# A change to a kernel

A Trainium2 kernel in raw Bass. Each change is traced through the code before it is run; then its result is given, and at the end why.

## The inputs

From the reference program:

~~~python
kernel_name = 'mk_gnn_ffn_d1_gnn_r32_2986a3'
~~~

The reference program's inputs, by name, type and shape:

~~~text
x: float32 [10000, 768]
src: int32 [10000]
dst: int32 [10000]
L0_gnn_W1: float32 [768, 2048]
L0_gnn_a1_src: float32 [4, 512]
L0_gnn_a1_dst: float32 [4, 512]
L0_gnn_b1: float32 [2048]
L0_gnn_W2: float32 [2048, 768]
L0_gnn_a2_src: float32 [1, 768]
L0_gnn_a2_dst: float32 [1, 768]
L0_gnn_b2: float32 [768]
L0_ffn_w_fc: float32 [96, 768]
L0_ffn_b_fc: float32 [96]
L0_ffn_w_proj: float32 [768, 96]
L0_ffn_b_proj: float32 [768]
L0_ffn_alpha_e: float32 [3]
L0_ffn_alpha_r: float32 [3]
~~~

## The kernel

This version passes the check below. Parts that the changes do not touch are left out, as marked.

~~~python
from contextlib import ExitStack
import numpy as np
import concourse.bass as bass
from concourse import mybir
ALU = mybir.AluOpType
ACT = mybir.ActivationFunctionType
AX = mybir.AxisListType
F32 = mybir.dt.float32
F16 = mybir.dt.float16
I32 = mybir.dt.int32
N = 10000
E = 10000
D = 768
HEADS, HID = 4, 512
DH = HEADS * HID
F = 96
DC = D // 128
KC = DH // 128
EP, EC = 128, 79
FULL, TAIL = E // EC, E % EC
SN = 500
NS = N // SN
TN = 125
NT = SN // TN
WN = 50
NW = N // WN
# ... lines 27 to 33 stand in the diff
OE = 128
# ... lines 35 to 38 left out
        self.count, self.step = N // nodes, nodes // WN
LAYER1 = Plan(WN, WE, NW + 1)
LAYER2 = Plan(OT, OE, 2 * (NW + 1))
TABLE = LAYER2.chunks + LAYER2.count + 1
FAR = 1.0e6
LOW = -1.0e30
SX = 2.0 ** 11
SA = 2.0 ** 14
W2C = D + 4
W2 = D + 2
EPS = 1e-5
class Chain:
    def __init__(self, eng, sem, base=0):
        self.eng, self.sem, self.base, self.n = eng, sem, base, 0
    def put(self, ins):
        self.n += 1
        return ins.then_inc(self.sem, 1)
    def wait(self):
        self.eng.wait_ge(self.sem, self.base + self.n)
    def link(self, ins):
        self.put(ins)
        self.wait()
class Mem:
    def __init__(self, nc, ctx, tag):
        self.nc, self.ctx, self.tag, self.sems = nc, ctx, tag, []
        ctx.callback(self.free_semaphores)
    def free_semaphores(self):
        self.nc.clear_and_free_semaphores(self.sems)
        self.nc.all_engine_barrier()
    def sb(self, name, shape, dt=F32):
        return self.ctx.enter_context(self.nc.sbuf_tensor(f"{self.tag}_{name}", shape, dt))
    def ps(self, name, shape, dt=F32):
        return self.ctx.enter_context(self.nc.psum_tensor(f"{self.tag}_{name}", shape, dt))
    def sem(self, name):
        self.sems.append(self.nc.alloc_semaphore(f"{self.tag}_{name}"))
        return self.sems[-1]
def row_parts(rows):
    cut = rows // 16 * 16
    return [(0, cut), (cut, rows)] if rows % 16 else [(0, rows)]
def persistent(nc, ctx, c):
    c.ident = ctx.enter_context(nc.sbuf_tensor("ident", [128, 128], F32))
    c.ones = ctx.enter_context(nc.sbuf_tensor("ones", [128, 128], F32))
    c.table = ctx.enter_context(nc.sbuf_tensor("table", [1, TABLE], I32))
def layer_weights(nc, ctx, c):
    c.b1 = ctx.enter_context(nc.sbuf_tensor("b1c", [128, KC], F32))
    c.b1s = ctx.enter_context(nc.sbuf_tensor("b1s", [128, KC], F32))
    c.scale = ctx.enter_context(nc.sbuf_tensor("scale", [128, 16], F32))
    c.w1h, c.w1l = (ctx.enter_context(nc.sbuf_tensor(n, [128, DC, DH], F16)) for n in ("w1h", "w1l"))
    c.w2h, c.w2l = (ctx.enter_context(nc.sbuf_tensor(n, [128, KC, W2C], F16)) for n in ("w2h", "w2l"))
def stage_constants(nc, c):
    with ExitStack() as ctx:
# ... lines 90 to 93 left out
        def _(pool):
            nc.gpsimd.memset(c.ident[:], 0.0).then_inc(zeroed, 1)
            nc.gpsimd.memset(c.ones[:], 1.0).then_inc(done, 1)
            pool.wait_ge(zeroed, 1)
            nc.gpsimd.affine_select(out=c.ident[:], in_=c.ident[:], compare_op=ALU.not_equal, fill=1.0, base=0,
                                    pattern=[[-1, 128]], channel_multiplier=1).then_inc(done, 1)
# ... lines 100 to 137 stand in the diff
            with eng.Fori(1, NJ - 1) as j:
# ... lines 139 to 142 left out
        def within(s, lo=0, hi=NS):
            return lo <= s < hi if isinstance(s, int) else True
        @block.sync
        def _(sp):
            def hold(sem, value):
                sp.wait_ge(sem, value)
# ... lines 149 to 208 stand in the diff
                    q.put(nc.vector.bn_aggr(mv[:, b, t], stats[:, t].rearrange("p a b -> p (a b)")))
                q.wait()
                nc.vector.tensor_scalar(ve[:, b], mv[:, b, :, 1], EPS, None, ALU.add).then_inc(var_ready, 1)
            def refine(u, b):
                q = Chain(dve, chain, PER * u + 3 * NT)
                dve.wait_ge(pow_ready, u + 1)
# ... lines 215 to 250 stand in the diff
                dve.wait_ge(w1_in[k], 16)
                for side, a in ((0, asrc), (1, adst)):
                    for h in range(HEADS):
                        cols = slice(h * HID, h * HID + HID)
                        at = side * HEADS + h
                        if ch.n >= 2:
                            dve.wait_ge(v_chain, ch.n - 1)
# ... lines 258 to 329 stand in the diff
        self.nc, self.c, self.io, self.dst, self.loaded = nc, c, io, dst, loaded
        self.raw = m.sb("wraw", [128, KC * W2C])
# ... lines 332 to 338 left out
        self.edges, self.before = m.sb("edges", [EP, NW // 8, EC]), m.sb("before", [EP, NW])
# ... lines 340 to 343 left out
        self.pm, self.pb = m.ps("pm", [4, 128]), m.ps("pb", [128, 4])
        self.pw = m.ps("pw", [1, NW])
        self.b_in, self.w1_in, self.w2_in, self.a_in = (m.sem(n) for n in ("b_in", "w1_in", "w2_in", "a_in"))
# ... lines 347 to 350 left out
        self.scale_ready, self.hi, self.lo = m.sem("scale_ready"), m.sem("hi"), m.sem("lo")
# ... lines 352 to 367 left out
        step = n // self.PIECES
        hi, lo = (flat(c.w1h), flat(c.w1l)) if which == 0 else (flat(c.w2h), flat(c.w2l))
# ... lines 370 to 373 left out
        for which in range(2):
# ... lines 375 to 388 left out
        ch = Chain(dve, self.steps)
# ... lines 390 to 392 left out
        part = NW // 8
# ... lines 394 to 440 left out
        for i, hi, lo, raw in self.parts(0):
# ... lines 442 to 456 left out
        for i, hi, lo, raw in self.parts(1):
# ... lines 458 to 465 left out
LOWS = 128
HIGHS = -(-N // LOWS)
BF16 = mybir.dt.bfloat16
class Match:
    SIDES = (("src", 1, 4), ("dst", 2, 3))
    def __init__(self, nc, c, m, table, src, dst, gsrc, gdst):
        self.nc, self.c, self.table = nc, c, table
# ... lines 473 to 488 left out
        self.rows = [m.ps(f"rows{b}", [EP, 512]) for b in range(2)]
# ... lines 490 to 536 left out
        for i, (side, at, n) in enumerate(self.items):
# ... lines 538 to 570 left out
    def tensor(self, pe):
# ... lines 572 to 593 left out
        for i, (side, at, n) in enumerate(self.items):
            if i >= 2:
                pe.wait_ge(self.apart_ready, i - 1)
            for k in range(n):
                ins = pe.matmul(self.spread[i % 2][:, k], self.pick[:, at + k:at + k + 1].broadcast_to([EC, LOWS]),
# ... lines 599 to 603 left out
def stage_softmax(nc, c, io, table, rec, heads, extra=None, matched=False, tag="sm"):
    H = heads
    with ExitStack() as ctx:
# ... lines 607 to 613 stand in the diff
        raw, l, ls = (m.sb(n, [EP, H, EC]) for n in ("raw", "l", "ls"))
# ... lines 615 to 622 left out
        loaded, init = m.sem("loaded"), m.sem("init")
        got_src, got_dst = m.sem("got_src"), m.sem("got_dst")
        chain, edge_ready, turned, carry_ready, back = (m.sem(n) for n in ("chain", "edge_ready", "turned",
                                                                         "carry_ready", "back"))
        shifted, exps, record_ready, stored = (m.sem(n) for n in ("shifted", "exps", "record_ready", "stored"))
# ... lines 628 to 669 left out
        def _(dve):
# ... lines 671 to 742 left out
            nc.vector.memset(raw[:], 0.0).then_inc(shifted, 1)
            dve.wait_ge(exps, 2)
            scan(a, cont, ex, ALU.mult, ALU.add, 0.0, False)
            scan(b, pen_l, a, ALU.add, ALU.max, LOW, True)
# ... lines 747 to 752 stand in the diff
            for h in range(H):
                ch.put(nc.vector.tensor_tensor(record[:, :, 4 + h], exs[:, h], first[:], ALU.mult))
            ch.wait()
            nc.vector.memset(raw[:], 0.0).then_inc(record_ready, 1)
# ... lines 757 to 766 left out
        def _(pe):
# ... lines 768 to 771 left out
            for n in range(4):
                pe.wait_ge(edge_ready, n + 1)
                pe.transpose(pe_t[0:H, 0, 0:EP], edge[:, 0], c.ident[0:EP, 0:EP])
                pe.transpose(pe_t[0:H, 1, 0:EP], edge[:, 1], c.ident[0:EP, 0:EP]).then_inc(turned, 1)
# ... lines 776 to 783 stand in the diff
    return range(at, at + 2) if 0 <= at < WPS else range(0)
# ... lines 785 to 796 left out
def windows_with_extras(eng, c, plan, first, count, chunk, any_of_them=None):
# ... lines 798 to 809 left out
    for half in range(2):
        sp.dma_start(slots[XE * half:XE * half + XE, :], rec[bass.ds(start, XE), :]).then_inc(sem, 16)
def extra_slot_math(nc, ch, plan, slots, rel, far, off, idx, idx_ready, w, heads):
# ... lines 813 to 816 left out
    nc.vector.tensor_tensor(idx[nodes, :], slots[nodes, 9:10], far[nodes, :], ALU.add).then_inc(idx_ready, 1)
    ch.put(nc.vector.tensor_copy(w[edges, :], slots[edges, 0:heads]))
    ch.link(nc.vector.tensor_scalar(w[nodes, :], slots[nodes, 4:4 + heads], slots[nodes, 8:9], None, ALU.subtract))
def stage_layers(nc, c, io, dr):
    with ExitStack() as ctx:
# ... lines 822 to 828 stand in the diff
        is_edge, is_self = m.sb("is_edge", [128, 1]), m.sb("is_self", [128, 1])
# ... lines 830 to 834 left out
        near = m.sb("near", [128, 2, WN], F16)
# ... lines 836 to 842 stand in the diff
        xw, xwh, xwl = m.sb("xw", [128, HEADS]), m.sb("xwh", [128, HEADS], F16), m.sb("xwl", [128, HEADS], F16)
# ... lines 844 to 846 left out
        (init, posed, slots_in, idx_ready, mask_ready, looked, a_ready, z_done, zh_ready, zl_ready, p1_done, ex_ready,
         y_ready, g_ready, gh_ready, gl_ready, tile_done, h2a, h2b, chain, setup, held, paused,
         xslots_free, xslots_in, xidx_ready, xgathered, xa_ready, xz_done, xz_added, xchain) = (m.sem(n) for n in (
             "init", "posed", "slots_in", "idx_ready", "mask_ready", "looked", "a_ready", "z_done", "zh_ready", "zl_ready",
             "p1_done", "ex_ready", "y_ready", "g_ready", "gh_ready", "gl_ready", "tile_done", "h2a", "h2b", "chain",
# ... lines 852 to 858 stand in the diff
            return tile[:, 2 * k:2 * k + 2, :, WN * i:WN * i + WN].rearrange("p k h n -> p (k h) n")
        @block.sync
        def _(sp):
            def load_slots(q, first):
                if not first:
# ... lines 864 to 869 stand in the diff
                load_extra_slots(nc, sp, c, LAYER1, dr.rec1, xslots, xslots_in, w, k)
            def body(s, first, last):
# ... lines 872 to 874 left out
                sp.dma_start(dr.x1[strip, :], io["x"][strip, :]).then_inc(x_copied, 16)
                for t in range(NT):
                    sp.wait_ge(h2a, NT * s + t + 1)
# ... lines 878 to 886 stand in the diff
            sp.wait_ge(init, 3)
            load_slots(0, True)
            windows_with_extras(sp, c, LAYER1, 0, WPS, extra_chunk)
            body(0, True, False)
# ... lines 891 to 898 stand in the diff
            nc.gpsimd.iota(posi[:], pattern=[[1, 128]], base=-WE, channel_multiplier=0).then_inc(posed, 1)
            nc.gpsimd.iota(idx[:, 0:1], pattern=[[0, 1]], base=-WE, channel_multiplier=1).then_inc(posed, 1)
            def hold(sem, value):
                pool.wait_ge(sem, value)
                pool.sem_inc(held, 1)
            pool.wait_ge(posed, 2)
            def gather(q, first):
                hold(idx_ready, q + 1)
# ... lines 907 to 917 stand in the diff
            with pool.Fori(1, NS) as q:
                gather(q, False)
                windows_with_extras(pool, c, LAYER1, WPS * q, WPS, extra_chunk)
# ... lines 921 to 927 stand in the diff
# ... lines 928 to 936 left out
            for i in range(WPS):
# ... lines 938 to 940 left out
                for h in range(HEADS):
                    ch.put(nc.vector.tensor_copy(slots[:, i, h:h + 1], is_self[:]))
# ... lines 943 to 951 stand in the diff
                qc.put(nc.vector.tensor_tensor(rel[:], slots[:, :, 9], woff[:], ALU.add))
                qc.link(nc.vector.tensor_tensor(own[:], slots[:, :, 10], wself[:], ALU.add))
                qc.put(nc.vector.tensor_scalar(woff[:], woff[:], step_off[:, 0:1], None, ALU.add))
                qc.put(nc.vector.tensor_scalar(wself[:], wself[:], step_self[:, 0:1], None, ALU.add))
# ... lines 956 to 961 stand in the diff
                nc.vector.tensor_scalar(mask[:, i % 2], pos[:], rel[:, i:i + 1], None, ALU.is_equal).then_inc(mask_ready, 1)
            def weights(qc, q):
# ... lines 964 to 984 left out
            def extra_chunk(i, w, k):
                xc = Chain(dve, xchain, XPER * k)
                dve.wait_ge(xslots_in, 32 * k + 32)
                extra_slot_math(nc, xc, LAYER1, xslots, xrel, xfar, xoff[:, bass.ds(i, 1)], xidx, xidx_ready, xw, HEADS)
                xc.put(nc.vector.tensor_scalar(near[:, 0], pos[:, WE:], xrel[:, 0:1], None, ALU.is_equal))
# ... lines 990 to 996 stand in the diff
                nc.vector.tensor_tensor(al[:, 0], m_, of(xwl), ALU.mult).then_inc(xa_ready, 1)
                dve.wait_ge(xz_done, k + 1)
                for j in range(3):
# ... lines 1000 to 1002 left out
                    part, total = as_window(ex[:, 0]), as_window(y[:, 0])
# ... lines 1004 to 1016 left out
            def elu_low(s, k):
                dve.wait_ge(gh_ready, KC * s + k + 1)
                nc.vector.tensor_tensor(gl[:, k, 0:SN], y[:, k % 2], gh[:, k, 0:SN], ALU.subtract).then_inc(gl_ready, 1)
            def body(s, first, last):
# ... lines 1021 to 1026 stand in the diff
                        elu_low(s, k - 1)
# ... lines 1028 to 1031 left out
                    if k == ROWS_CHUNK + 1:
                        qc.wait()
                    for i in masks_beside(k):
# ... lines 1035 to 1058 stand in the diff
                assert last or qc.n == per, qc.n
            qc = Chain(dve, setup, ch.n)
            slot_math(qc, 0, True)
            qc.wait()
            for i in range(WPS):
                window_mask(0, i, True)
# ... lines 1065 to 1071 stand in the diff
            assert qc.n == per, qc.n
# ... lines 1073 to 1079 left out
        def _(act):
            def high_parts(q, i):
                for k in range(3):
# ... lines 1083 to 1088 stand in the diff
                    if not (first and k < 2):
# ... lines 1090 to 1093 left out
                    nc.scalar.activation(y[:, k % 2], p, ACT.Identity, bias=c.b1s[:, k:k + 1], scale=c.scale[:, 9:10])\
# ... lines 1095 to 1103 stand in the diff
                nc.scalar.activation(gh[:, k, 0:SN], y[:, k % 2], ACT.Copy).then_inc(gh_ready, 1)
# ... lines 1105 to 1111 stand in the diff
                body(s, False, False)
            body(NS - 1, False, True)
        @block.tensor
        def _(pe):
            pe.wait_ge(init, 2)
            def look_up(q, i):
                pe.wait_ge(mask_ready, WPS * q + i + 1)
# ... lines 1119 to 1131 stand in the diff
                        pe.wait_ge(zl_ready, 3 * (WPS * q + i - 1) + k + 1)
                    for d in (2 * k, 2 * k + 1):
# ... lines 1134 to 1140 stand in the diff
                ins.then_inc(xz_done, 1)
# ... lines 1142 to 1201 left out
        slots, rows, acc = m.sb("slots", [128, REC]), m.sb("rows", [128, D]), m.sb("acc", [OT, D])
        rel, far, idx, w_ = m.sb("rel", [128, 1]), m.sb("far", [128, 1]), m.sb("idx", [128, 1], I32), m.sb("w", [128, 1])
        offi, off = m.sb("offi", [128, NO], I32), m.sb("off", [128, NO])
        posi, pos, att = m.sb("posi", [128, 128], I32), m.sb("pos", [128, 128]), m.sb("att", [128, 128])
        pa, pb = m.ps("pa", [128, 512]), m.ps("pb", [128, D - 512])
# ... lines 1207 to 1269 left out
GT = 10
# ... lines 1271 to 1276 left out
ROWS_AT, LOOKS_AT, WEIGHTS_AT, REST_AT = 3, 4, 7, 9
# ... lines 1278 to 1295 left out
        xt = m.sb("xt", [128, 2, DC, OT])
        rows = m.sb("rows", [OE, GT, D])
        slots = m.sb("slots", [OE, GT, REC])
        rel, far, woff, rel_now, w_now = (m.sb(n, [OE, GT]) for n in ("rel", "far", "woff", "rel_now", "w_now"))
# ... lines 1300 to 1305 left out
        stats, mv = m.sb("stats", [OT, 2, 2, 6]), m.sb("mv", [OT, 2, 2])
        ve, nm, rough, sq, rstd, shift = (m.sb(n, [OT, 2]) for n in ("ve", "nm", "rough", "sq", "rstd", "shift"))
# ... lines 1308 to 1324 left out
        gathered = [m.sem(f"gathered{b}") for b in range(GT)]
# ... lines 1326 to 1396 left out
            def hold(sem, value):
                pool.wait_ge(sem, value)
                pool.sem_inc(held, 1)
# ... lines 1400 to 1647 left out
def build(nc, ins, out):
# ... lines 1649 to 1662 stand in the diff
            stage_layers(nc, c, io, dr)
        stage_softmax(nc, c, io, dr.logit2, dr.rec2, 1, matched=True, tag="sm2")
        stage_extra_rows(nc, c, io, dr)
        stage_output(nc, c, io, dr)
def kernel(**inputs):
# ... lines 1668 to 1670 left out
    arrays, ins = {}, {}
    for name, value in inputs.items():
        a = np.ascontiguousarray(value)
        arrays[f"in_{name}_dram"] = a
        ins[name] = nc.dram_tensor(f"in_{name}_dram", a.shape, mybir.dt.from_np(a.dtype), kind="ExternalInput").ap()
# ... lines 1676 to 1679 left out
~~~

## The check

Each version is built for the chip and then run in the instruction-level simulator with its race detector on. The run must end, and the outputs must be finite and agree with the reference within bounds. A version can fail by a data race, a semaphore race, a deadlock, NaN or inf, wrong values, a read of memory that it has not written, or a refusal by the build. The simulator fills memory that was never written with NaN and refuses most reads of bytes that still belong to an earlier tile.

## Change 1, to the kernel above

~~~diff
--- before.py
+++ after.py
@@ -27,7 +27,7 @@
 WPS = SN // WN
 WE = 128 - WN
 XE = 64
-REC = 12
+REC = 16
 MAX_CHUNKS = E // XE + 1
 PAD = 128
 OT = 100
@@ -100,38 +100,33 @@
             pool.wait_ge(done, 2)
 NB = 4
 NJ = NS // NB
-POOL_LOWS = (1, 3)
-def stage_normalise(nc, c, io, dr):
+TW1 = 2 * HEADS + 2
+def stage_logits(nc, c, io, dr):
     with ExitStack() as ctx:
-        m = Mem(nc, ctx, "nrm")
+        m = Mem(nc, ctx, "lgt")
         w1 = m.sb("w1", [128, DC, DH])
         asrc, adst = m.sb("asrc", [128, DH]), m.sb("adst", [128, DH])
         junk = m.sb("junk", [128, 2, HID])
-        v1 = m.sb("v1", [128, DC, 2 * HEADS])
-        xb = m.sb("xb", [TN, NB, NT, D])
-        parts = m.sb("parts", [TN, NB, NT, 2, D], F16)
-        stats = m.sb("stats", [TN, NT, 2, 6])
-        mv = m.sb("mv", [TN, NB, NT, 2])
+        v1, vsum = m.sb("v1", [128, DC, 2 * HEADS]), m.sb("vsum", [TN, 2 * HEADS])
+        x = m.sb("x", [TN, NB, NT, D])
+        stats, mv = m.sb("stats", [TN, NT, 2, 6]), m.sb("mv", [TN, NB, NT, 2])
         ve, rough, rstd = (m.sb(n, [TN, NB, NT]) for n in ("ve", "rough", "rstd"))
         sq, spare, power = m.sb("sq", [TN, NT]), m.sb("spare", [1, 1]), m.sb("power", [TN, NT])
         xt = m.sb("xt", [128, 2, DC, 128])
-        logit = m.sb("logit", [TN, NB, NT, 2 * HEADS])
+        shift = m.sb("shift", [TN, NT, 2 * HEADS])
+        table = m.sb("table", [TN, NB, NT, TW1])
         pt = [m.ps(f"pt{i}", [128, 2, 512]) for i in range(2)]
-        pl = [m.ps(f"pl{i}", [2 * HEADS, NT, 128]) for i in range(2)]
-        pb = [m.ps(f"pb{i}", [TN, NT, 2 * HEADS]) for i in range(2)]
-        turned_logits = m.sb("turned_logits", [2 * HEADS, 2, NT, 128])
-        weights, v_chain, init, held = m.sem("weights"), m.sem("v_chain"), m.sem("init"), m.sem("held")
-        xin, stored, logits_out = ([m.sem(f"{n}{b}") for b in range(NB)] for n in ("xin", "stored", "logits_out"))
-        held_pe, w1_in = m.sem("held_pe"), [m.sem(f"w1_in{k}") for k in range(DC)]
-        chain, var_ready, pow_ready = m.sem("chain"), m.sem("var_ready"), m.sem("pow_ready")
-        xs_ready, hi_ready, lo_ready, pool_lo_ready = (m.sem(n) for n in ("xs_ready", "hi_ready", "lo_ready", "pool_lo_ready"))
-        turned, xt_ready, logits_done, row_ready, turned_back, logit_ready = (m.sem(n) for n in (
-            "turned", "xt_ready", "logits_done", "row_ready", "turned_back", "logit_ready"))
+        pd = [m.ps(f"pd{i}", [TN, NT, 2 * HEADS]) for i in range(2)]
+        pv = m.ps("pv", [TN, 2 * HEADS])
+        weights, v_chain, vsum_done, vsum_ready, init = (m.sem(n) for n in ("weights", "v_chain", "vsum_done", "vsum_ready", "init"))
+        w1_in = [m.sem(f"w1_in{k}") for k in range(DC)]
+        xin, stored = ([m.sem(f"{n}{b}") for b in range(NB)] for n in ("xin", "stored"))
+        held, chain, var_ready, pow_ready, rstd_ready = (m.sem(n) for n in ("held", "chain", "var_ready", "pow_ready", "rstd_ready"))
+        turned, xt_ready, dots_done, table_chain, table_ready = (m.sem(n) for n in (
+            "turned", "xt_ready", "dots_done", "table_chain", "table_ready"))
         block = ctx.enter_context(nc.Block())
         x_rows = io["x"].rearrange("(s p t) d -> s p t d", p=TN, t=NT)
-        t_rows = dr.parts.rearrange("(s p t) d -> s p (t d)", p=TN, t=NT)
-        l_rows = dr.logit1.rearrange("(s p t) d -> s p (t d)", p=TN, t=NT)
-        VECTOR_LOWS = [t for t in range(NT) if t not in POOL_LOWS]
+        t_rows = dr.logit1.rearrange("(s p t) w -> s p (t w)", p=TN, t=NT)
         def rounds(eng, step):
             for b in range(NB):
                 step(b, b, 0)
@@ -149,60 +144,52 @@
                 sp.sem_inc(held, 1)
             def load(s, b):
                 for lo, hi in row_parts(TN):
-                    sp.dma_start(xb[lo:hi, b], x_rows[s, lo:hi]).then_inc(xin[b], 16)
-            def store_logits(s, b):
-                hold(logit_ready, s + 1)
+                    sp.dma_start(x[lo:hi, b], x_rows[s, lo:hi]).then_inc(xin[b], 16)
+            def store(s, b):
+                hold(table_ready, s + 1)
                 for lo, hi in row_parts(TN):
-                    sp.dma_start(l_rows[s, lo:hi], logit[lo:hi, b].rearrange("p t k -> p (t k)")).then_inc(logits_out[b], 16)
+                    sp.dma_start(t_rows[s, lo:hi], table[lo:hi, b].rearrange("p t w -> p (t w)")).then_inc(stored[b], 16)
             def step(s, b, j):
-                hold(hi_ready, NT * s + NT)
-                hold(lo_ready, len(VECTOR_LOWS) * (s + 1))
-                hold(pool_lo_ready, len(POOL_LOWS) * (s + 1))
-                for lo, hi in row_parts(TN):
-                    sp.dma_start(t_rows[s, lo:hi], parts[lo:hi, b].rearrange("p t k d -> p (t k d)")).then_inc(stored[b], 16)
                 if within(s + NB):
                     hold(turned, NT * s + NT)
+                    hold(var_ready, s + 1)
                     load(s + NB, b)
                 if within(s - 2):
-                    store_logits(s - 2, (b - 2) % NB)
-            load(0, 0)
+                    store(s - 2, (b - 2) % NB)
             for tile, src in ((asrc, "a1_src"), (adst, "a1_dst")):
                 sp.dma_start(tile[:], io[src].rearrange("(a h) d -> a (h d)", a=1).broadcast_to([128, DH])).then_inc(weights, 16)
             for k in range(DC):
                 sp.dma_start(w1[:, k], io["W1"][128 * k:128 * k + 128, :]).then_inc(w1_in[k], 16)
-            for b in range(1, NB):
+            for b in range(NB):
                 load(b, b)
             rounds(sp, step)
-            store_logits(NS - 2, NB - 2)
-            store_logits(NS - 1, NB - 1)
+            store(NS - 2, NB - 2)
+            store(NS - 1, NB - 1)
             for b in range(NB):
                 sp.wait_ge(stored[b], 32 * NJ)
-                sp.wait_ge(logits_out[b], 32 * NJ)
         @block.gpsimd
         def _(pool):
             nc.gpsimd.memset(power[:], -0.5).then_inc(init, 1)
             pool.wait_ge(init, 2)
             def rough_rstd(u, b):
                 pool.wait_ge(var_ready, u + 1)
+                if within(u, NB):
+                    pool.wait_ge(rstd_ready, u + 1 - NB)
                 nc.gpsimd.tensor_tensor(rough[:, b], ve[:, b], power[:], ALU.pow).then_inc(pow_ready, 1)
             def step(s, b, j):
-                for t in POOL_LOWS:
-                    pool.wait_ge(hi_ready, NT * s + t + 1)
-                    nc.gpsimd.tensor_tensor(parts[:, b, t, 1], xb[:, b, t], parts[:, b, t, 0], ALU.subtract)\
-                        .then_inc(pool_lo_ready, 1)
                 if within(s + 1):
                     rough_rstd(s + 1, (b + 1) % NB)
             rough_rstd(0, 0)
             rounds(pool, step)
         @block.vector
         def _(dve):
-            PER = 2 * NT + NT + 4
+            PER = 2 * NT + NT + 3
             def statistics(u, b, j):
                 q = Chain(dve, chain, PER * u)
                 dve.wait_ge(xin[b], 32 * (j + 1))
                 for t in range(NT):
                     for half in range(2):
-                        q.put(nc.vector.bn_stats(stats[:, t, half], xb[:, b, t, half * (D // 2):(half + 1) * (D // 2)]))
+                        q.put(nc.vector.bn_stats(stats[:, t, half], x[:, b, t, half * (D // 2):(half + 1) * (D // 2)]))
                 q.wait()
                 nc.vector.memset(spare[:], 0.0)
                 for t in range(NT):
@@ -215,36 +202,31 @@
                 q.link(nc.vector.tensor_tensor(sq[:], rough[:, b], rough[:, b], ALU.mult))
                 q.link(nc.vector.tensor_tensor(sq[:], sq[:], ve[:, b], ALU.mult))
                 q.link(nc.vector.tensor_scalar(sq[:], sq[:], -0.5 * SX, 1.5 * SX, ALU.mult, ALU.add))
-                q.link(nc.vector.tensor_tensor(rstd[:, b], rough[:, b], sq[:], ALU.mult))
-            def copy_logits(s, b, j):
-                dve.wait_ge(turned_back, s + 1)
+                nc.vector.tensor_tensor(rstd[:, b], rough[:, b], sq[:], ALU.mult).then_inc(rstd_ready, 1)
+            def finish(s, b, j):
+                q = Chain(dve, table_chain, 2 * s)
+                dve.wait_ge(rstd_ready, s + 1)
                 if within(s, NB):
-                    dve.wait_ge(logits_out[b], 32 * j)
-                nc.vector.tensor_copy(logit[:, b], pb[b % 2][:]).then_inc(logit_ready, 1)
-            def copy_rows(s, b):
-                dve.wait_ge(logits_done, NT * s + NT)
-                if within(s, 2):
-                    dve.wait_ge(turned_back, s - 1)
-                nc.vector.tensor_scalar(turned_logits[:, b % 2, :, 0:TN], pl[b % 2][:, :, 0:TN], 1.0 / SX, None, ALU.mult)\
-                    .then_inc(row_ready, 1)
+                    dve.wait_ge(stored[b], 32 * j)
+                q.put(nc.vector.tensor_tensor(shift[:], mv[:, b, :, 0:1].broadcast_to([TN, NT, 2 * HEADS]),
+                                              vsum[:].rearrange("p (a h) -> p a h", a=1).broadcast_to([TN, NT, 2 * HEADS]),
+                                              ALU.mult))
+                nc.vector.tensor_copy(table[:, b, :, 2 * HEADS], mv[:, b, :, 0])
+                nc.vector.tensor_copy(table[:, b, :, 2 * HEADS + 1], rstd[:, b])
+                q.wait()
+                dve.wait_ge(dots_done, NT * s + NT)
+                q.link(nc.vector.tensor_tensor(shift[:], pd[b % 2][:], shift[:], ALU.subtract))
+                nc.vector.scalar_tensor_tensor(out=table[:, b, :, 0:2 * HEADS], in0=shift[:], scalar=1.0 / SX,
+                                               in1=rstd[:, b].rearrange("p (t a) -> p t a", a=1).broadcast_to([TN, NT, 2 * HEADS]),
+                                               op0=ALU.mult, op1=ALU.mult).then_inc(table_ready, 1)
             def step(s, b, j):
-                for t in range(NT):
-                    nc.vector.tensor_scalar(xb[:, b, t], xb[:, b, t], mv[:, b, t, 0:1], rstd[:, b, t:t + 1], ALU.subtract,
-                                            ALU.mult).then_inc(xs_ready, 1)
                 if within(s + 1):
                     statistics(s + 1, (b + 1) % NB, j + (b + 1) // NB)
-                for t in VECTOR_LOWS:
-                    dve.wait_ge(hi_ready, NT * s + t + 1)
-                    nc.vector.tensor_tensor(parts[:, b, t, 1], xb[:, b, t], parts[:, b, t, 0], ALU.subtract).then_inc(lo_ready, 1)
                 if within(s - 1):
-                    copy_rows(s - 1, (b - 1) % NB)
+                    finish(s - 1, (b - 1) % NB, j - (b < 1))
                 if within(s + 1):
                     refine(s + 1, (b + 1) % NB)
-                if within(s - 2):
-                    copy_logits(s - 2, (b - 2) % NB, j - (b < 2))
             nc.vector.memset(xt[:], 0.0).then_inc(init, 1)
-            statistics(0, 0, 0)
-            refine(0, 0)
             ch = Chain(dve, v_chain)
             dve.wait_ge(weights, 32)
             for k in range(DC):
@@ -258,72 +240,58 @@
                         ch.put(nc.vector.tensor_tensor_reduce(
                             out=junk[:, ch.n % 2], in0=w1[:, k, cols], in1=a[:, cols], scale=1.0, scalar=0.0,
                             op0=ALU.mult, op1=ALU.add, accum_out=v1[:, k, at:at + 1]))
+            dve.wait_ge(vsum_done, 1)
+            nc.vector.tensor_copy(vsum[:], pv[:]).then_inc(vsum_ready, 1)
+            statistics(0, 0, 0)
+            refine(0, 0)
+            dve.wait_ge(vsum_ready, 1)
             rounds(dve, step)
-            copy_rows(NS - 1, NB - 1)
-            copy_logits(NS - 2, NB - 2, NJ - 1)
-            copy_logits(NS - 1, NB - 1, NJ - 1)
+            finish(NS - 1, NB - 1, NJ - 1)
         @block.scalar
         def _(act):
-            def step(s, b, j):
-                for t in range(NT):
-                    act.wait_ge(xs_ready, NT * s + t + 1)
-                    if t == 0 and within(s, NB):
-                        act.wait_ge(stored[b], 32 * j)
-                    nc.scalar.activation(parts[:, b, t, 0], xb[:, b, t], ACT.Copy).then_inc(hi_ready, 1)
-                    if t:
-                        copy_turned(s, t - 1)
-                    elif within(s, 1):
-                        copy_turned(s - 1, NT - 1)
             def copy_turned(s, t):
                 act.wait_ge(turned, NT * s + t + 1)
                 if within(s, 1) or t >= 2:
-                    act.wait_ge(logits_done, NT * s + t - 1)
+                    act.wait_ge(dots_done, NT * s + t - 1)
                 nc.scalar.activation(xt[:, t % 2, :, 0:TN].rearrange("p (g c) n -> p g c n", g=2),
                                      pt[t % 2][:, :, 0:3 * 128].rearrange("p g (c n) -> p g c n", n=128)[:, :, :, 0:TN],
                                      ACT.Copy).then_inc(xt_ready, 1)
+            def step(s, b, j):
+                for t in range(NT):
+                    copy_turned(s, t)
             act.wait_ge(init, 2)
             rounds(act, step)
-            copy_turned(NS - 1, NT - 1)
         @block.tensor
         def _(pe):
-            def turn(s, b, t):
-                pe.wait_ge(xs_ready, NT * s + t + 1)
+            def turn(s, b, t, j):
+                if t == 0:
+                    pe.wait_ge(xin[b], 32 * (j + 1))
                 if within(s, 1) or t >= 2:
                     pe.wait_ge(xt_ready, NT * s + t - 1)
                 for k in range(DC):
                     o = pt[t % 2][:, k // 3, 128 * (k % 3):128 * (k % 3) + TN]
-                    ins = pe.transpose(o, xb[:, b, t, 128 * k:128 * k + 128], c.ident[0:TN, 0:TN])
+                    ins = pe.transpose(o, x[:, b, t, 128 * k:128 * k + 128], c.ident[0:TN, 0:TN])
                 ins.then_inc(turned, 1)
-            def logits(s, b, t):
+            def dots(s, b, t):
                 pe.wait_ge(xt_ready, NT * s + t + 1)
                 if t == 0 and within(s, 2):
-                    pe.wait_ge(row_ready, s - 1)
+                    pe.wait_ge(table_ready, s - 1)
                 for k in range(DC):
-                    ins = pe.matmul(pl[b % 2][:, t, 0:TN], v1[:, k], xt[:, t % 2, k, 0:TN], start=(k == 0), stop=(k == DC - 1))
-                ins.then_inc(logits_done, 1)
-            def turn_back(s, b):
-                pe.wait_ge(row_ready, s + 1)
-                if within(s, 2):
-                    pe.wait_ge(logit_ready, s - 1)
-                pe.sem_inc(held_pe, 1)
-                for t in range(NT):
-                    ins = pe.transpose(pb[b % 2][:, t], turned_logits[:, b % 2, t, 0:TN], c.ident[0:2 * HEADS, 0:2 * HEADS])
-                ins.then_inc(turned_back, 1)
+                    ins = pe.matmul(pd[b % 2][:, t], xt[:, t % 2, k, 0:TN], v1[:, k], start=(k == 0), stop=(k == DC - 1))
+                ins.then_inc(dots_done, 1)
             def step(s, b, j):
                 for t in range(NT):
-                    turn(s, b, t)
-                    if t >= 2:
-                        logits(s, b, t - 2)
+                    turn(s, b, t, j)
+                    if t:
+                        dots(s, b, t - 1)
                     elif within(s, 1):
-                        logits(s - 1, (b - 1) % NB, NT - 2 + t)
-                    if t == 2 and within(s, 2):
-                        turn_back(s - 2, (b - 2) % NB)
+                        dots(s - 1, (b - 1) % NB, NT - 1)
             pe.wait_ge(v_chain, 2 * HEADS * DC)
+            for k in range(DC):
+                ins = pe.matmul(pv[:], c.ones[:, 0:TN], v1[:, k], start=(k == 0), stop=(k == DC - 1))
+            ins.then_inc(vsum_done, 1)
             rounds(pe, step)
-            logits(NS - 1, NB - 1, NT - 2)
-            logits(NS - 1, NB - 1, NT - 1)
-            turn_back(NS - 2, NB - 2)
-            turn_back(NS - 1, NB - 1)
+            dots(NS - 1, NB - 1, NT - 1)
 class Weights:
     PIECES = 4
     def __init__(self, nc, c, io, m, dst, loaded):
@@ -607,7 +575,8 @@
         m = Mem(nc, ctx, tag)
         src, dst = m.sb("src", [EP, EC], I32), m.sb("dst", [EP, EC], I32)
         prev, nxt = m.sb("prev", [EP, EC], I32), m.sb("nxt", [EP, EC], I32)
-        gsrc, gdst = m.sb("gsrc", [EP, EC, 2 * H]), m.sb("gdst", [EP, EC, 2 * H])
+        width = table.shape[1]
+        gsrc, gdst = m.sb("gsrc", [EP, EC, width]), m.sb("gdst", [EP, EC, width])
         record = m.sb("record", [EP, EC, REC])
         pads = m.sb("pads", [E + PAD - EP * EC, REC])
         first, cont, pen_f, pen_l = (m.sb(n, [EP, EC]) for n in ("first", "cont", "pen_f", "pen_l"))
@@ -747,6 +716,9 @@
             ch.link(nc.vector.tensor_tensor(b[:], b[:], exs[:], ALU.add))
             ch.link(nc.vector.tensor_scalar(b[:], b[:], 1e-16, None, ALU.add))
             ch.link(nc.vector.reciprocal(a[:], b[:]))
+            if width > 2 * H:
+                ch.put(nc.vector.tensor_copy(record[:, :, 11:13], gsrc[:, :, 2 * H:2 * H + 2]))
+                ch.put(nc.vector.tensor_copy(record[:, :, 13:15], gdst[:, :, 2 * H:2 * H + 2]))
             by_head = lambda lo: record[:, :, lo:lo + H].rearrange("p c h -> p h c")
             ch.put(nc.vector.tensor_tensor(by_head(0), ex[:], a[:], ALU.mult))
             ch.link(nc.vector.tensor_tensor(exs[:], exs[:], a[:], ALU.mult))
@@ -776,8 +748,9 @@
                 pe.wait_ge(carry_ready, n + 1)
                 pe.transpose(pe_b[0:EP, 0:H], edge_t[:, 0], c.ident[0:H, 0:H]).then_inc(back, 1)
 ROWS_CHUNK, MASKS_CHUNK, WEIGHTS_CHUNK = 4, 5, 12
+EARLY_ROWS = {8: 0, 10: 1}
 STEPS = NT * KC
-XPER = 19
+XPER = 25
 AT_STEP = {1 + 6 * i: i for i in range(WPS)}
 def masks_beside(k):
     at = 2 * (k - MASKS_CHUNK)
@@ -822,7 +795,11 @@
         m = Mem(nc, ctx, "lay")
         zh, zl = (m.sb(n, [128, DC, HEADS, SN], F16) for n in ("zh", "zl"))
         gh, gl = (m.sb(n, [128, KC, SN + 4], F16) for n in ("gh", "gl"))
-        rows = m.sb("rows", [128, 2, 2 * D], F16)
+        raw = m.sb("raw", [128, 2, D])
+        rows_lo = raw[:].rearrange("p b d -> p (b d)").bitcast(F16).rearrange("p (b d) -> p b d", b=2)
+        rows_hi = m.sb("rows_hi", [128, 2, D], F16)
+        mean, scale, bias = (m.sb(n, [128, WPS]) for n in ("mean", "scale", "bias"))
+        xscale, xmean = m.sb("xscale", [128, 1]), m.sb("xmean", [128, 1])
         slots = m.sb("slots", [128, WPS, REC])
         rel, far, own = m.sb("rel", [128, WPS]), m.sb("far", [128, WPS]), m.sb("own", [128, WPS])
         woff, wself = m.sb("woff", [128, WPS]), m.sb("wself", [128, WPS])
@@ -836,7 +813,7 @@
         w, wh, wl = m.sb("w", [128, WPS, HEADS]), m.sb("wh", [128, WPS, HEADS], F16), m.sb("wl", [128, WPS, HEADS], F16)
         ah, al = (m.sb(n, [128, 2, HEADS, WN], F16) for n in ("ah", "al"))
         ex, y = m.sb("ex", [128, 2, SN]), m.sb("y", [128, 2, SN])
-        h2 = m.sb("h2", [128, 2, W2C])
+        h2 = m.sb("h2", [128, W2C])
         b2 = m.sb("b2", [128, W2C])
         xslots, xoff = m.sb("xslots", [128, REC]), m.sb("xoff", [128, WPS])
         xrel, xfar, xidx = m.sb("xrel", [128, 1]), m.sb("xfar", [128, 1]), m.sb("xidx", [128, 1], I32)
@@ -852,7 +829,8 @@
              "setup", "held", "paused",
              "xslots_free", "xslots_in", "xidx_ready", "xgathered", "xa_ready", "xz_done", "xz_added", "xchain"))
         gathered = [m.sem(f"gathered{b}") for b in range(2)]
-        h2_out = [m.sem(f"h2_out{b}") for b in range(2)]
+        h2_out, scale_ready, hi_done, normed, lo_done, xrows_ready = (m.sem(n) for n in (
+            "h2_out", "scale_ready", "hi_done", "normed", "lo_done", "xrows_ready"))
         b2_in, x_copied = m.sem("b2_in"), m.sem("x_copied")
         block = ctx.enter_context(nc.Block())
         def window_shape(tile, k, i):
@@ -864,6 +842,9 @@
                     sp.wait_ge(a_ready, WPS * q)
                 for i in range(WPS // 2 if first else WPS):
                     load_records(sp, c, LAYER1, dr.rec1, slots, slots_in, WPS * q + i, i)
+                sp.dma_start(slots[WE:128, :, 11:13],
+                             dr.logit1[bass.ds(SN * q, SN), 2 * HEADS:TW1].rearrange("(i p) w -> p i w", p=WN),
+                             allow_slow_non_contiguous=True).then_inc(slots_in, 16)
             def extra_chunk(i, w, k):
                 sp.wait_ge(xslots_free, k + 1)
                 sp.sem_inc(paused, 1)
@@ -878,9 +859,8 @@
                     sp.wait_ge(h2b, NT * s + t + 1)
                     for lo, hi in row_parts(TN):
                         node = SN * s + TN * t + lo
-                        sp.dma_start(dr.h2[bass.ds(node, hi - lo), :], h2[lo:hi, t % 2, 0:D]).then_inc(h2_out[t % 2], 16)
-                        sp.dma_start(dr.logit2[bass.ds(node, hi - lo), :], h2[lo:hi, t % 2, D:D + 2])\
-                            .then_inc(h2_out[t % 2], 16)
+                        sp.dma_start(dr.h2[bass.ds(node, hi - lo), :], h2[lo:hi, 0:D]).then_inc(h2_out, 16)
+                        sp.dma_start(dr.logit2[bass.ds(node, hi - lo), :], h2[lo:hi, D:D + 2]).then_inc(h2_out, 16)
                 if not last:
                     windows_with_extras(sp, c, LAYER1, WPS * (s + 1), WPS, extra_chunk)
             sp.dma_start(b2[:, 0:D], io["b2"].rearrange("(a d) -> a d", a=1).broadcast_to([128, D])).then_inc(b2_in, 16)
@@ -891,8 +871,7 @@
             with sp.Fori(1, NS - 1) as s:
                 body(s, False, False)
             body(NS - 1, False, True)
-            for b in range(2):
-                sp.wait_ge(h2_out[b], 64 * (NT // 2) * NS)
+            sp.wait_ge(h2_out, 64 * NT * NS)
             sp.wait_ge(x_copied, 16 * NS)
         @block.gpsimd
         def _(pool):
@@ -907,11 +886,11 @@
                 for i in range(WPS):
                     if not (first and i < 2):
                         hold(z_done, 3 * (WPS * q + i - 1))
-                    nc.gpsimd.indirect_dma_start(rows[:, i % 2, :], None, dr.parts[:, :], bass.IndirectOffsetOnAxis(
+                    nc.gpsimd.indirect_dma_start(raw[:, i % 2, :], None, io["x"][:, :], bass.IndirectOffsetOnAxis(
                         ap=idx[:, i:i + 1], axis=0), bounds_check=N - 1, oob_is_err=False).then_inc(gathered[i % 2], 16)
             def extra_chunk(i, w, k):
                 hold(xidx_ready, 2 * k + 2)
-                nc.gpsimd.indirect_dma_start(rows[:, 0, :], None, dr.parts[:, :], bass.IndirectOffsetOnAxis(
+                nc.gpsimd.indirect_dma_start(raw[:, 0, :], None, io["x"][:, :], bass.IndirectOffsetOnAxis(
                     ap=xidx[:, 0:1], axis=0), bounds_check=N - 1, oob_is_err=False).then_inc(xgathered, 16)
             gather(0, True)
             windows_with_extras(pool, c, LAYER1, 0, WPS, extra_chunk)
@@ -921,7 +900,7 @@
         @block.vector
         def _(dve):
             ch = Chain(dve, setup)
-            nc.vector.memset(rows[:], 0.0).then_inc(init, 1)
+            nc.vector.memset(raw[:], 0.0).then_inc(init, 1)
             nc.vector.memset(gh[:, :, SN:], 0.0).then_inc(init, 1)
             nc.vector.memset(b2[:, D:W2C], 0.0)
             nc.vector.memset(gl[:, :, SN:], 0.0)
@@ -943,9 +922,9 @@
                 ch.put(nc.vector.tensor_scalar(slots[:, i, 9:10], place[:], 0.0, None, ALU.max))
             ch.wait()
             nc.vector.memset(near[:], 0.0).then_inc(init, 1)
-            per = 10 + WPS
+            per = 13 + WPS
             def slot_math(qc, q, first):
-                dve.wait_ge(slots_in, 16 * WPS * (q + 1))
+                dve.wait_ge(slots_in, 16 * (WPS + 1) * (q + 1))
                 if not first:
                     for b in range(2):
                         dve.wait_ge(gathered[b], 16 * (WPS // 2) * q)
@@ -956,6 +935,17 @@
                 qc.put(nc.vector.tensor_scalar(xoff[:], xoff[:], float(-SN), None, ALU.add))
                 qc.link(nc.vector.tensor_scalar(far[:], rel[:], float(WN), FAR, ALU.is_ge, ALU.mult))
                 nc.vector.tensor_tensor(idx[:], own[:], far[:], ALU.add).then_inc(idx_ready, 1)
+                qc.put(nc.vector.tensor_copy(mean[:], slots[:, :, 11]))
+                qc.link(nc.vector.scalar_tensor_tensor(out=scale[:], in0=rel[:], scalar=float(WN), in1=slots[:, :, 12],
+                                                       op0=ALU.is_lt, op1=ALU.mult))
+                qc.link(nc.vector.scalar_tensor_tensor(out=bias[:], in0=mean[:], scalar=-1.0, in1=scale[:], op0=ALU.mult,
+                                                       op1=ALU.mult))
+                nc.vector.memset(far[:], 0.0).then_inc(scale_ready, 1)
+            def low_rows(rc, q, i):
+                at = raw[:, i % 2]
+                dve.wait_ge(hi_done, WPS * q + i + 1)
+                rc.link(nc.vector.tensor_scalar(at, at, mean[:, i:i + 1], scale[:, i:i + 1], ALU.subtract, ALU.mult))
+                nc.vector.tensor_tensor(rows_lo[:, i % 2, 0:D], at, rows_hi[:, i % 2], ALU.subtract).then_inc(lo_done, 1)
             def window_mask(q, i, first):
                 if not (first and i < 2):
                     dve.wait_ge(looked, WPS * q + i - 1)
@@ -990,7 +980,16 @@
                 xc.link(nc.vector.tensor_scalar(xwh[:], xw[:], SA, None, ALU.mult))
                 xc.link(nc.vector.scalar_tensor_tensor(out=xwl[:], in0=xw[:], scalar=SA, in1=xwh[:], op0=ALU.mult,
                                                        op1=ALU.subtract))
+                for part, at in ((slice(0, XE), 11), (slice(XE, 128), 13)):
+                    xc.put(nc.vector.tensor_copy(xmean[part], xslots[part, at:at + 1]))
+                    xc.put(nc.vector.scalar_tensor_tensor(out=xscale[part], in0=xrel[part], scalar=float(WN),
+                                                          in1=xslots[part, at + 1:at + 2], op0=ALU.is_lt, op1=ALU.mult))
+                xc.wait()
                 nc.vector.memset(xfar[:], 0.0).then_inc(xslots_free, 1)
+                dve.wait_ge(xgathered, 16 * k + 16)
+                xc.link(nc.vector.tensor_scalar(raw[:, 0], raw[:, 0], xmean[:, 0:1], xscale[:, 0:1], ALU.subtract, ALU.mult))
+                xc.link(nc.vector.tensor_copy(rows_hi[:, 0], raw[:, 0]))
+                nc.vector.tensor_tensor(rows_lo[:, 0, 0:D], raw[:, 0], rows_hi[:, 0], ALU.subtract).then_inc(xrows_ready, 1)
                 of = lambda t: t[:].rearrange("p (h a) -> p h a", a=1).broadcast_to([128, HEADS, WN])
                 m_ = near[:, 0:1, :].broadcast_to([128, HEADS, WN])
                 nc.vector.tensor_tensor(ah[:, 0], m_, of(xwh), ALU.mult)
@@ -1021,6 +1020,7 @@
                 q = s + 1
                 gc = Chain(dve, chain, KC * s)
                 qc = Chain(dve, setup, q * per + ch.n)
+                rc = Chain(dve, normed, WPS * q)
                 for k in range(KC):
                     elu(gc, s, k, first)
                     if k:
@@ -1035,24 +1035,27 @@
                         window_mask(q, i, False)
                     if k == WEIGHTS_CHUNK:
                         weights(qc, q)
+                    if k in EARLY_ROWS:
+                        low_rows(rc, q, EARLY_ROWS[k])
                     if k in (WEIGHTS_CHUNK + 1, WEIGHTS_CHUNK + 2):
                         spread(qc, q, k - WEIGHTS_CHUNK - 1, False)
                 elu_low(s, KC - 1)
                 extras = None if last else has_extras(dve, c, LAYER1, WPS * q, WPS)
                 for what, n in second_phase():
                     if what == "window" and not last:
+                        if 1 <= n < WPS - 1:
+                            low_rows(rc, q, n + 1)
                         low_parts(q, n)
                         if n + 2 < WPS:
                             spread(qc, q, n + 2, False)
                     if what == "tile":
                         dve.wait_ge(tile_done, NT * s + n + 1)
-                        if not (first and n < 2):
-                            dve.wait_ge(h2_out[n % 2], 64 * ((NT * s + n) // 2) if isinstance(s, int) else
-                                        64 * (NT // 2) * s + 64 * (n // 2))
+                        if not (first and n < 1):
+                            dve.wait_ge(h2_out, 64 * NT * s + 64 * n)
                         oa, ob = pm[2 * (n % 2)], pm[2 * (n % 2) + 1]
-                        nc.vector.scalar_tensor_tensor(out=h2[:, n % 2, 0:512], in0=oa[:], scalar=c.scale[:, 11:12],
+                        nc.vector.scalar_tensor_tensor(out=h2[:, 0:512], in0=oa[:], scalar=c.scale[:, 11:12],
                                                        in1=b2[:, 0:512], op0=ALU.mult, op1=ALU.add).then_inc(h2a, 1)
-                        nc.vector.scalar_tensor_tensor(out=h2[:, n % 2, 512:W2], in0=ob[:, 0:W2 - 512], scalar=c.scale[:, 11:12],
+                        nc.vector.scalar_tensor_tensor(out=h2[:, 512:W2], in0=ob[:, 0:W2 - 512], scalar=c.scale[:, 11:12],
                                                        in1=b2[:, 512:W2], op0=ALU.mult, op1=ALU.add).then_inc(h2b, 1)
                 if not last:
                     windows_with_extras(dve, c, LAYER1, WPS * q, WPS, extra_chunk, extras)
@@ -1065,7 +1068,11 @@
             weights(qc, 0)
             spread(qc, 0, 0, True)
             spread(qc, 0, 1, True)
+            rc = Chain(dve, normed)
+            low_rows(rc, 0, 0)
             for i in range(WPS):
+                if i + 1 < WPS:
+                    low_rows(rc, 0, i + 1)
                 low_parts(0, i)
                 if i + 2 < WPS:
                     spread(qc, 0, i + 2, True)
@@ -1083,6 +1090,12 @@
                     act.wait_ge(z_done, 3 * (WPS * q + i) + k + 1)
                     nc.scalar.activation(window_shape(zh, k, i), pz[k][:, 0:2 * HEADS * WN].rearrange("p (k n) -> p k n", n=WN),
                                          ACT.Copy, scale=1.0 / SA).then_inc(zh_ready, 1)
+            def high_rows(q, i):
+                if i < 2:
+                    act.wait_ge(scale_ready, q + 1)
+                act.wait_ge(gathered[i % 2], 16 * (WPS // 2) * q + 16 * (i // 2 + 1))
+                nc.scalar.activation(rows_hi[:, i % 2], raw[:, i % 2], ACT.Identity, bias=bias[:, i:i + 1],
+                                     scale=scale[:, i:i + 1]).then_inc(hi_done, 1)
             def body(s, first, last):
                 for k in range(KC):
                     act.wait_ge(p1_done, KC * s + k + 1)
@@ -1095,9 +1108,13 @@
                         .then_inc(y_ready, 1)
                     if k:
                         high(s, k - 1)
+                    if k in EARLY_ROWS and not last:
+                        high_rows(s + 1, EARLY_ROWS[k])
                 high(s, KC - 1)
                 for what, n in second_phase():
                     if what == "window" and not last:
+                        if 1 <= n < WPS - 1:
+                            high_rows(s + 1, n + 1)
                         high_parts(s + 1, n)
             def high(s, k):
                 act.wait_ge(g_ready, KC * s + k + 1)
@@ -1105,7 +1122,10 @@
             act.wait_ge(init, 3)
             for i in range(WPS // 2, WPS):
                 load_records(act, c, LAYER1, dr.rec1, slots, slots_in, i, i)
+            high_rows(0, 0)
             for i in range(WPS):
+                if i + 1 < WPS:
+                    high_rows(0, i + 1)
                 high_parts(0, i)
             body(0, True, False)
             with act.Fori(1, NS - 1) as s:
@@ -1119,13 +1139,14 @@
                 pe.matmul(look[:, i], mask[:, i % 2], slots[:, i, 4:9], start=True, stop=True).then_inc(looked, 1)
             def window_products(d, b):
                 o = pz[d // 2][:, d % 2 * HEADS * WN:(d % 2 + 1) * HEADS * WN]
-                high, low = (rows[:, b, part * D + 128 * d:part * D + 128 * d + 128] for part in range(2))
+                high, low = (part[:, b, 128 * d:128 * d + 128] for part in (rows_hi, rows_lo))
                 flat = lambda t: t[:, b].rearrange("p h n -> p (h n)")
                 pe.matmul(o, high, flat(ah), start=True, stop=False)
                 pe.matmul(o, high, flat(al), start=False, stop=False)
                 return pe.matmul(o, low, flat(ah), start=False, stop=True)
             def window(q, i, first):
-                pe.wait_ge(gathered[i % 2], 16 * (WPS // 2) * q + 16 * (i // 2 + 1))
+                pe.wait_ge(hi_done, WPS * q + i + 1)
+                pe.wait_ge(lo_done, WPS * q + i + 1)
                 pe.wait_ge(a_ready, WPS * q + i + 1)
                 for k in range(3):
                     if not (first and i == 0):
@@ -1134,7 +1155,7 @@
                         ins = window_products(d, i % 2)
                     ins.then_inc(z_done, 1)
             def extra_chunk(i, w, k):
-                pe.wait_ge(xgathered, 16 * k + 16)
+                pe.wait_ge(xrows_ready, k + 1)
                 pe.wait_ge(xa_ready, k + 1)
                 for d in range(DC):
                     ins = window_products(d, 0)
@@ -1649,14 +1670,13 @@
     io = {name.removeprefix("L0_gnn_").removeprefix("L0_ffn_"): ap for name, ap in ins.items()}
     dr, c = Names(), Names()
     dr.out = out
-    dr.parts = nc.dram_tensor("parts", [N, 2 * D], F16).ap()
-    dr.logit1, dr.logit2 = nc.dram_tensor("logit1", [N, 2 * HEADS], F32).ap(), nc.dram_tensor("logit2", [N, 2], F32).ap()
+    dr.logit1, dr.logit2 = nc.dram_tensor("logit1", [N, TW1], F32).ap(), nc.dram_tensor("logit2", [N, 2], F32).ap()
     dr.rec1, dr.rec2 = (nc.dram_tensor(f"rec{n}", [E + PAD, REC], F32).ap() for n in (1, 2))
     dr.h2, dr.x1 = nc.dram_tensor("h2", [N, D], F32).ap(), nc.dram_tensor("x1", [N, D], F32).ap()
     with ExitStack() as ctx:
         persistent(nc, ctx, c)
         stage_constants(nc, c)
-        stage_normalise(nc, c, io, dr)
+        stage_logits(nc, c, io, dr)
         with ExitStack() as big:
             layer_weights(nc, big, c)
             stage_softmax(nc, c, io, dr.logit1, dr.rec1, HEADS, extra=Weights, tag="sm1")
~~~

### Trace

1. Hunks in order.
 - REC goes 12 to 16: records, slots, xslots and rec1/rec2 widen.
 - stage_normalise becomes stage_logits. It has x, table, shift and vsum in SBUF, PSUM pt/pd/pv, and new semaphores vsum_done, vsum_ready, rstd_ready, dots_done, table_chain, table_ready.
 - Softmax: gsrc/gdst take the table's width, and two copies fill record columns 11:15.
 - EARLY_ROWS is added and XPER goes 19 to 25.
 - Layers: rows becomes raw (fp32), rows_hi, and rows_lo as an F16 view of raw. mean/scale/bias/xmean/xscale are new, and h2 is single.
 - SP gains a slots DMA and h2_out is one semaphore. The pool gathers x.
 - DVE gains slot_math lines, low_rows and extra_chunk lines. ACT gains high_rows. PE waits change.
 - build: parts is dropped and logit1 is [N, 10].

2. Start of stage_logits. DVE puts DC·2·HEADS = 48 reductions. PE waits `v_chain, 2 * HEADS * DC` = 48, multiplies ones[:,0:125] by v1 and increments vsum_done. DVE copies pv and waits for its own vsum_ready. This is linear, with no cycle. ones comes from stage_constants. PSUM is pt at 2 banks each, pd twice and pv once: 7 banks if each small tensor takes a bank. pd has the shape of the former pb, which PE also wrote while DVE read its twin.

3. DVE counts. statistics puts 8+4 = 12 and refine links 3, so PER = 15 = 3·4+3 agrees. The last refine instruction moves to rstd_ready, and finish waits `rstd_ready, s + 1`. finish puts 1 and links 1, which fits base 2s. At step s DVE runs statistics(s+1), finish(s-1), refine(s+1). Does refine(s+1) overwrite an rstd still in use? Its buffer was last used by finish(s-3), earlier on the same queue.

4. Buffers of four. rough_rstd(4) waits rstd_ready 1, so refine(0) has read rough. x[b] reload waits turned 4s+4 and var_ready s+1, which covers PE and bn_stats. finish(4) waits stored[0] ≥ 32. At s=16, b=0, j=4 the call is finish(15,3,3): stored[3] ≥ 96, the three stores 3, 7, 11. The last is finish(19,3,4), 128. In the loop's first trip finish(3,3,0) waits for 0, which is correct.

5. PE. turn(s,t) waits xt_ready 4s+t-1, that is, the copy of t-2 out of the same pt. dots(s,0) waits table_ready s-1, so finish(s-2) has read pd of the same parity. Can that lock? finish(s-1) needs dots(s-1,3), issued after turn(s,0), which needs only xin and an older copy. No cycle. Each dots group ends before the next start flag clears the bank's bits. The Trainium skill's PSUM page says only bits are cleared, not data, so finished columns survive.

6. Values. rstd carries SX, and the table holds (x·v − mean·vsum)·rstd/SX in columns 0:8, mean in 8, SX·rstd in 9. Later rows become SX times the normalised x, as parts did. The two uncounted table copies precede the counted instruction on the same in-order queue.

7. Softmax. width is 10 for logit1 and 2 for logit2, so sm2 skips the copies. The copies are put on ch before the link, and record_ready follows ch.wait. Who writes record column 15, and columns 11:15 for one head? With H=1 the head loops write only columns 0 and 4, so the passing record must already be filled elsewhere; that line is left out. The gather lines are left out as well.

8. Slots. SP sends 5 records plus one new DMA, ACT 5: 11·16 = 176, equal to `16 * (WPS + 1) * (q + 1)` at q=0. Later, SP sends 10 plus 1. The view of nodes SN·q+50i+p onto partitions 78..127 is [50,10,2] on both sides. Record rows take columns 11:13 from gsrc, and column 10 is the source gathered. Reload waits a_ready WPS·q, after slot_math's reads. slot_math adds 3 chain increments: per 10 to 13, correct.

9. rows_lo lies over raw. Window i occupies bytes 0..1535 of raw[:, i%2]. `rows_lo = at − rows_hi` reads fp32 at byte 4d and writes at 2d, so an ascending pass never overwrites unread input. The vector page warns of overlap in two-port modes, and says tensor_tensor has none. ACT's reading is finished, since `hi_done` is awaited before the in-place write.

10. Could stale F16 pairs become NaN for slots that the gather skips as out of bounds? fp32 exponent 255 would need the upper F16 to have exponent 31, so finite F16 gives finite fp32. Scale is 0 and bias is a zero there, so the row is 0. The first fill is `memset(raw[:], 0.0)`.

11. Reuse of raw. The gather of window i waits z_done 3·(10q+i−1), so PE has finished window i−2, which read both rows_lo and rows_hi. ACT waits for that gather before it writes rows_hi. mean/scale/bias are rewritten at the next slot_math, after low_rows has awaited every hi_done of the earlier ten.

12. Cycles in the second phase. At n=1 ACT runs high_rows(2), needing window 0 on PE; DVE runs low_rows(2), then low_parts(1). PE window 1 needs zl of window 0, produced at n=0. At n=8 row 9 needs z_done of window 7. No cycle. rc counts 2 early plus rows 2..9 = 10 = WPS. The prologue covers 0, then 1..9. At k=8 high_rows needs scale_ready from slot_math, run earlier in the body at an unprinted line. The unguarded DVE call stands beside the equally unguarded `weights(qc, q)`, so a skip for the last strip must lie in the unprinted lines.

13. Extra chunks. New chain increments: 4 puts and 2 links = 6, so XPER 25 agrees. xslots_free follows xc.wait, after the new xslots reads. Edges use columns 11:12 (source), nodes 13:14 (destination), matching idx. PE waits xrows_ready. Window 8's use of slot 0 is over because low_parts of the windows precede on DVE. The next idx_ready comes after DVE's xz_done wait.

14. h2. Tile n of strip s waits 64·(4s+n), the whole total of earlier stores (4 DMAs of 16 each). The first tile skips. SP needs only h2a/h2b for it. The final total is 5120.

15. Space in the layer stage. rows_hi +3072, h2 −3088, mean/scale/bias +120, xmean/xscale +8, slots +160, xslots +16: net +288 bytes. Seen large parts: weights 98560, zh/zl 48000, gh/gl 32256, raw 6144, rows_hi 3072, h2 and b2 6176, ex/y 8000, ah/al 1600, ident/ones 1024, together 204832 of about 212,800. The rest is small, though several declarations and TABLE's size are unprinted, so the total cannot be formed exactly. The softmax growth is about 2.5 KB beside weights and wraw.

16. Weighing. No printed line yields a race, a lock or a wrong count. The riskiest access is rows_lo written over raw, closed by the hi_done wait and the z_done hold on the gather. What remains is SBUF room and record filling in unseen lines. The forecast is a pass.

Verdict before the run: it passes the check (chance of passing: 80 in 100).

### Result

The version failed with a data race.

~~~text
RaceCondition: Single-core race (core 0)
WRITE(lgt_shift) without proper synchronization with prior op READ(lgt_shift) which is DVE instruction #553, but this WRITE is only synchronized with DVE instructions through #552.
Prior Instruction I-1005 : DVE TensorScalarPtr wait:S[lgt_table_chain]>=38 out=[dt.float32@lgt_table_set+80:[[160, 125], [10, 4], [1, 8]]] in=[dt.float32@lgt_shift_set:[[32, 125], [1, 32]], 0.00048828125, dt.float32@lgt_rstd_set+8:[[16, 125], [1, 4], [0, 8]]] op0=AluOpType.mult reverse0=False op1=AluOpType.mult reverse1=False apply_transpose=False is_tensor_scalar_addr=False is_scalar_tensor_tensor=True is_tensor_tensor_scan=False negate_second_output=False  update:S[lgt_table_ready]++1
Current Instruction I-1008 : DVE TensorTensor wait:S[lgt_stored3]>=128 out=[dt.float32@lgt_shift_set:[[32, 125], [1, 32]]] in=[dt.float32@lgt_mv_set+24:[[32, 125], [2, 4], [0, 8]], dt.float32@lgt_vsum_set:[[8, 125], [0, 4], [1, 8]]] op=AluOpType.mult  update:S[lgt_table_chain]++1
~~~

## Trying a fix

The message names one buffer, `lgt_shift`. The prior instruction waits `lgt_table_chain` >= 38 and reads it: that is the last instruction of `finish(18)`, with base 36, one put and one link. The current one waits `lgt_stored3` >= 128 = 32·4 and writes it: the first instruction of `finish(NS - 1, NB - 1, NJ - 1)`. The reader increments only `table_ready`, on which DVE never waits. In earlier steps `refine` and the next `statistics` make DVE wait on later DVE instructions, which covers the read. Step 19 has neither, since `within(s + 1)` is false, so the two calls meet directly. The single `shift` tile of the new `finish` set this off. With the single tile kept, a repair must order the previous `finish` before the write; a wait on `table_ready` for s inside `finish` does so for every pair. The printed `low_rows` and `extra_chunk` reuse is already ordered.

~~~diff
--- before.py
+++ after.py
@@ -207,4 +207,6 @@
                 q = Chain(dve, table_chain, 2 * s)
                 dve.wait_ge(rstd_ready, s + 1)
+                if within(s, 1):
+                    dve.wait_ge(table_ready, s)
                 if within(s, NB):
                     dve.wait_ge(stored[b], 32 * j)
~~~

Before `finish(s)`, exactly s calls have incremented `table_ready`, all earlier on DVE, so the wait can be met and covers the last read of `shift`. For `finish(19)` it asks for 19, which `finish(18)` supplies. No count, tile or semaphore is added, and no cycle forms. The remaining risk is a fault that this one hid in the softmax or layer stage: unprinted record filling, the guard around DVE's early rows, or SBUF room. Chance of passing: 77 in 100.

The patched version passed the check.

The run confirms that the wait closes the race and that no other fault shows under the check; the patched version was not run on a chip. It cures the fault: a true completion wait between strip 18's reader and strip 19's writer. It undoes nothing of the change. Earlier `finish` calls already had such an order through `refine`, so one wait just before the tail call would likely also serve; no run tried that.

## Why change 1 failed

The rule comes from the message: under the check, DVE's queue order alone does not order a write after an earlier instruction's read. A wait on a completion at or behind the reader does. In the failing version the awaited links of `refine`, and the awaited puts of the next `statistics` where one ran, lent `shift` that order; before the change the tile did not exist. The runs do not settle whether a chip would be harmed. The Trainium skill's VectorE page measures stale same-engine reads after writes, and the order at fault here is the reverse.

The trace in hindsight. Step 3 fell short. Its answer for `rstd` holds, because awaited links of `refine` lie between the old use and the new write. But it asked only about `rstd`, closed with "earlier on the same queue", and did not ask who orders the next write of `shift`, although step 1 had listed that tile. Queue order was taken as completion order. Step 4 reached the decisive tail call, "The last is finish(19,3,4), 128", but checked only `stored`. Listing DVE's waits between the last instruction of one `finish` and the first `q.put` of the next, at the tail as well as in the loop, would have shown that neither `rstd_ready` nor `stored[3]` depends on the previous strip's reader.

Step 6 holds: SP waits on `table_ready`, the completion of an instruction behind the table copies, and such a wait covers them. Step 16's "No printed line yields a race" falls with step 3. The recounted values in steps 3, 4, 8 and 14 hold, and the patched version's pass bears out the rest of the forecast, SBUF room and record filling included.

To carry over. When a change adds a single-buffered scratch tile reused on one engine, find the wait that covers its last reader before each next write. Repeat this for the loop's tail, where guarded calls drop out and take their incidental waits with them.
